# A change to a kernel

A Trainium2 kernel in raw Bass. Each change is traced through the code before it is run; then its result is given, and at the end why.

## The inputs

From the reference program:

~~~python
kernel_name = 'mk_xattn_ffn_d1_seqx_r4_4ec89c'
~~~

The reference program's inputs, by name, type and shape:

~~~text
x: float32 [16, 128, 256]
ctx_1024: float32 [16, 128, 256]
L0_xattn_q_w: float32 [256, 256]
L0_xattn_k_w: float32 [256, 256]
L0_xattn_norm_w: float32 [256]
L0_xattn_gate_w: float32 [256, 256]
L0_xattn_gate_b: float32 [256]
L0_ffn_combine_weights: float32 [2048, 8]
L0_ffn_top_idx: int32 [512, 8]
L0_ffn_W1: float32 [8, 256, 1024]
L0_ffn_b1: float32 [8, 1024]
L0_ffn_W2: float32 [8, 1024, 256]
L0_ffn_b2: float32 [8, 256]
~~~

## The kernel

This version passes the check below. Parts that the changes do not touch are left out, as marked.

~~~python
import concourse.bass as bass
from concourse import mybir
from contextlib import ExitStack
def build_xattn_moe(nc, x_in, ctx_in, q_w, k_w, norm_w, gate_w, gate_b, comb_w, top_idx, W1, b1, W2, b2, out):
    F32, F32R, BF16, I32, U32 = (mybir.dt.float32, mybir.dt.float32r, mybir.dt.bfloat16,
                                 mybir.dt.int32, mybir.dt.uint32)
    ALU, ACT = mybir.AluOpType, mybir.ActivationFunctionType
    ds = bass.ds
    P = 128
    NB, S, H = x_in.shape
    N = NB * S
    KH = H // P
    NPAIR = NB // 2
    SCALE = float(H) ** -0.5
    C, NE = top_idx.shape
    FF = W1.shape[2]
    NF = FF // P
    NT = C // P
    ROW = H + NE
    LN_EPS, RMS_EPS = 1e-5, 1e-6
    PIECE = 512
    W1C = KH * FF
    WC = W1C + NF * H
    X_GROUPS = ((0, 2), (2, 4), (4, 10), (10, NB))
    IDX_PARTS = 8
    NCH = 4
    CH = WC // NCH
    DUP = 1024.0
    SKIP = 4096.0
# ... lines 30 to 35 stand in the diff
        def sb(name, shape, dt=F32):
            return ctx.enter_context(nc.sbuf_tensor(name, shape, dt))
        def sem(name):
            return ctx.enter_context(nc.semaphore(name))
        rows_dram = nc.dram_tensor("token_rows", [N, ROW], F32, kind="Internal").ap()
        ident = sb("ident", [P, P])
        causal = sb("causal", [P, 2 * S])
        norm_w_bc = sb("norm_w_bc", [P, 2 * H])
        norm_wT = sb("norm_wT", [P, KH])
        gate_b_bc = sb("gate_b_bc", [P, H])
        M_hi = sb("M_hi", [P, KH, H], F32R)
        M_lo = sb("M_lo", [P, KH, H], F32R)
        gateT_hi = sb("gateT_hi", [P, KH, H], F32R)
        gateT_lo = sb("gateT_lo", [P, KH, H], F32R)
        bias_rows = sb("bias_rows", [NE * NF, P])
        biasT = sb("biasT", [P, NE * NF])
# ... lines 52 to 57 left out
        idx_all = sb("idx_all", [P, NT, NE], I32)
        idx_f = sb("idx_f", [P, NT * NE])
        idx_rows = sb("idx_rows", [P, C * NE], I32)
# ... lines 61 to 76 left out
        hnT_hi = sb("hnT_hi", [P, 2, KH, 2 * S], F32R)
        hnT_lo = sb("hnT_lo", [P, 2, KH, 2 * S], F32R)
# ... lines 79 to 81 left out
        x2 = sb("x2", [P, 2, 2, H])
        xn2 = sb("xn2", [P, 2, 2, H])
# ... lines 84 to 86 left out
        rinv = sb("rinv", [P, 2])
# ... lines 88 to 90 left out
        rstd2 = sb("rstd2", [P, 2, 2])
        shift2 = sb("shift2", [P, 2, 2])
        w_raw = sb("w_raw", [P, WC])
        w_hi = sb("w_hi", [P, 2, WC], F32R)
        w_lo = sb("w_lo", [P, 2, WC], F32R)
        x_hi = sb("x_hi", [P, 2, KH, C], F32R)
        x_lo = sb("x_lo", [P, 2, KH, C], F32R)
        g_hi_own = sb("g_hi", [P, 2, C], F32R)
        g_lo_own = sb("g_lo", [P, 2, C], F32R)
        junk = sb("junk", [P, C], BF16)
        total = sb("total", [P, NT])
# ... lines 102 to 107 stand in the diff
            .rearrange("p (t c) -> p t c", t=NT)
        b2_bc = hn_cnat[:, :, :].rearrange("p a c -> p (a c)")
        g32 = keysT[:, :, :, :, :].rearrange("p s f k c -> p (s f) (k c)")
        g_hi = [g_hi_own[:, 0, :], g_hi_own[:, 1, :]] + [m[:, :, :].rearrange("p k h -> p (k h)") for m in (M_hi, M_lo)]
# ... lines 112 to 117 stand in the diff
        ps_q = banks[2][:, :].rearrange("p (k t) -> p k t", k=KH)
        ps_log = [banks[3][:, 0:2 * S], banks[4][:, 0:2 * S]]
# ... lines 120 to 130 stand in the diff
        gatew_in = sem("gate_weight_loaded")
        nw_in = sem("norm_w_broadcast_loaded")
        gb_in = sem("gate_b_broadcast_loaded")
        nwT_in = sem("norm_w_by_partition_loaded")
        bias_in = sem("bias_loaded")
        b2_in = sem("b2_loaded")
        idx_in = sem("idx_loaded")
        idxrows_in = sem("idx_rows_loaded")
        comb_in = sem("combine_copied")
        w_in = [sem(f"w_chunk_loaded{c}") for c in range(NCH)]
        consts = sem("pool_constants")
        ident_rdy = sem("ident_ready")
        seen_rdy = sem("seen_weights_ready")
        warm_rdy = sem("warm_up_operand_ready")
        setup_mm = sem("setup_products")
        setup_ev = sem("setup_evacuated")
# ... lines 147 to 163 left out
        log_rdy = sem("masked_logits_max")
# ... lines 165 to 183 left out
        shift_rdy = sem("x2_shift_ready")
        xn_rdy = sem("xn2_ready")
        x2_out = [sem(f"x2_stored{s}") for s in range(2)]
        xn_out = [sem(f"xn2_stored{s}") for s in range(2)]
        whi_rdy = sem("w_hi_ready")
        wlo0_rdy = sem("expert0_w_lo_ready")
# ... lines 190 to 195 stand in the diff
        xhi_rdy = sem("x_hi_ready")
        xlo_rdy = sem("x_lo_ready")
        up_mm = sem("up_product")
        g_rdy = sem("gelu_done")
        last_g_half = sem("last_gelu_first_half")
        last_glo_half = sem("last_g_lo_first_half")
        glo_rdy = sem("g_lo_ready")
# ... lines 203 to 213 left out
        def each_item(eng, body):
# ... lines 215 to 218 left out
            body(LAST, 1, 3)
        def each_pair(eng, body):
# ... lines 221 to 224 left out
            body(LAST - 2, 1, 2)
            body(LAST - 1, 0, 3)
            body(LAST, 1, 3)
        def has_second_next(pair):
# ... lines 229 to 252 stand in the diff
            return isinstance(item, int) and item == LAST
        def w_chunk(e, c):
            if c < KH:
                return W1[ds(e, 1), c * P:(c + 1) * P, :].rearrange("e p f -> p (e f)")
            t = NF // (NCH - KH)
            return W2[ds(e, 1), (c - KH) * t * P:(c - KH + 1) * t * P, :].rearrange("e (f p) d -> p (e f) d", p=P)
        def w_chunk_dst(c):
            dst = w_raw[:, c * CH:(c + 1) * CH]
            return dst if c < KH else dst.rearrange("p (f d) -> p f d", d=H)
        @block.sync
        def _(sp):
            x_v = x_in.rearrange("b s h -> s b h")
            c_v = ctx_in.rearrange("b s h -> s b h")
            def row_broadcast(dst, vec):
                n = vec.shape[0]
                return sp.dma_start(dst, vec.rearrange("(a h) -> a h", a=1).broadcast_to([P, n]))
# ... lines 269 to 282 left out
            for n in range(2):
                row_broadcast(norm_w_bc[:, n * H:(n + 1) * H], norm_w).then_inc(nw_in, 16)
# ... lines 285 to 287 left out
            load_x(3, 10, NB)
            for c in range(NCH):
                sp.dma_start(w_chunk_dst(c), w_chunk(0, c)).then_inc(w_in[c], 16)
            sp.dma_start(bias_rows[:, :], b1.rearrange("e (f p) -> (e f) p", p=P)).then_inc(bias_in, 16)
            sp.dma_start(idx_all[:, :, :], top_idx.rearrange("(p t) e -> p t e", t=NT)).then_inc(idx_in, 16)
            sp.dma_start(rows_dram[:, H:ROW], comb_w).then_inc(comb_in, 16)
            out_v = out.rearrange("b s h -> s b h")
            rows_v = rows_dram.rearrange("(b s) r -> s b r", s=S)
            def load_lists(part):
                n = C * NE // IDX_PARTS
                row_broadcast(idx_rows[:, part * n:(part + 1) * n],
# ... lines 299 to 304 stand in the diff
                sp.wait_ge(x2_rdy, r + 1)
                sp.dma_start(out_v[:, 2 * r:2 * r + 2, :], x2[:, r % 2, :, :]).then_inc(x2_out[r % 2], 16)
# ... lines 307 to 312 stand in the diff
                        sp.dma_start(rows_v[:, 2 * r + b, 0:H], xn2[:, r % 2, b, :]).then_inc(xn_out[r % 2], 16)
# ... lines 314 to 324 stand in the diff
            sp.wait_ge(pv_mm, NPAIR)
            row_broadcast(b2_bc, b2.rearrange("e h -> (e h)")).then_inc(b2_in, 16)
            with sp.Fori(2, NE) as e:
                for c in range(NCH):
                    sp.wait_ge(wlo_rdy, 8 * e - 16 + 2 * c + 2)
                    sp.dma_start(w_chunk_dst(c), w_chunk(e, c)).then_inc(w_in[c], 16)
        @block.gpsimd
        def _(pool):
            g = nc.gpsimd
            g.memset(junk[:, :], 0.0).then_inc(warm_rdy, 1)
            g.memset(ident[:, :], 0.0).then_inc(consts, 1)
            g.memset(half_neg[:, :, :], -0.5).then_inc(consts, 1)
            g.memset(causal[:, :], 0.0).then_inc(consts, 1)
            pool.wait_ge(consts, 3)
            g.affine_select(out=ident[:, :], in_=ident[:, :], compare_op=ALU.not_equal, fill=1.0, base=0,
# ... lines 340 to 345 stand in the diff
                    .then_inc(pow_rdy, 1)
            def hn_shifts(b0, b1_, powers):
                pool.wait_ge(pow_rdy, powers)
                g.tensor_tensor(hn_shift[:, b0:b1_], neg_mean[:, b0:b1_], pow_out[:, 1, b0:b1_], ALU.mult)\
                    .then_inc(hs_rdy, 1)
            def normed_rows(p, s):
                pool.wait_ge(hn_rdy, 2 * p + 2)
# ... lines 353 to 358 stand in the diff
            normed_rows(0, 0)
# ... lines 360 to 365 stand in the diff
                g.tensor_tensor(w_lo[:, 0, col], w_raw[:, col], w_hi[:, 0, col].bitcast(F32), ALU.subtract)\
                    .then_inc(wlo0_rdy, 1)
            def attention(p, s, use):
                pool.wait_ge(h_rdy, 2 * p + 2)
                g.tensor_tensor(x_plus_h[:, s, :], x_all[:, ds(p * (2 * H), 2 * H)],
                                h[:, s, :, :].rearrange("p b h -> p (b h)"), ALU.add).then_inc(xh_rdy, 1)
                if is_first(p):
# ... lines 373 to 375 left out
                if not is_last(p):
                    if not is_first(p):
# ... lines 378 to 383 stand in the diff
                else:
# ... lines 385 to 407 stand in the diff
            def gather_sums(e):
                for t in range(NT):
                    g.indirect_dma_start(accg[:, t, :], None, flat, list_of(e, t)).then_inc(acc_in, 16)
            def scatter_sums(e):
                for t in range(NT):
                    pool.wait_ge(new_rdy, NT * e + t + 1)
# ... lines 414 to 426 stand in the diff
                    scatter_sums(e - 1)
                    pool.wait_ge(scat, 16 * NT * e)
                    take_waits(pool)
                gather_sums(e)
                if e + 2 < NE:
# ... lines 432 to 434 left out
            for e in range(NE):
                expert(e, e % 2)
            scatter_sums(LAST)
            pool.wait_ge(scat, 16 * NT * NE)
        @block.scalar
        def _(act):
# ... lines 441 to 457 left out
            def M_high(m):
                act.wait_ge(setup_mm, m + 1)
                a.activation(M_hi[:, m, :], ps_log[m], ACT.Copy, scale=norm_wT[:, m:m + 1]).then_inc(setup_ev, 1)
            act.wait_ge(warm_rdy, 1)
            a.activation(rinv[:, :], junk[:, 0:2], ACT.Copy, scale=1.0)
# ... lines 463 to 469 left out
            act.wait_ge(setup_mm, 3)
            a.copy(gateT_hi[:, :, :], ps_gate).then_inc(setup_ev, 1)
            hn_transposed(1, 1)
            normed_transposed(1, 1)
            def normalised_x2(r, s, use):
# ... lines 475 to 482 stand in the diff
                act.wait_ge(n_rdy, p - 1)
                act.wait_ge(hn_rdy, 2 * p)
                act.wait_ge(hs_rdy, 1 if isinstance(p, int) else 2)
                for b in range(2):
                    a.activation(hn[:, s, b, :], x_all[:, ds((2 * p + b) * H, H)], ACT.Identity,
                                 bias=hn_shift[:, ds(2 * p + b, 1)], scale=pow_out[:, 1, ds(2 * p + b, 1)])\
                        .then_inc(hn_rdy, 1)
            def expert0_hi(p):
                col = ds(p * PIECE, PIECE)
                a.copy(w_hi[:, 0, col], w_raw[:, col]).then_inc(whi_rdy, 1)
            def attention(p, s, use):
                for b in range(2):
                    act.wait_ge(neg_rdy, 2 * p + b + 1)
                    a.activation(probs[:, b, :], probs[:, b, :], ACT.Exp, bias=neg_mx[:, b:b + 1], scale=SCALE,
# ... lines 497 to 502 stand in the diff
                    normed_transposed(p + 2, s)
                act.wait_ge(gate_rdy, 2 * p + 2)
                a.activation(gate_t, gate_t, ACT.Tanh, scale=0.5).then_inc(tanh_rdy, 1)
                if not is_last(p):
                    query(p + 1)
                    context_transposed(p + 1, 1 - s)
                if is_first(p):
                    for c in range(NCH):
# ... lines 511 to 559 stand in the diff
        def _(dve):
            v = nc.vector
# ... lines 562 to 571 left out
            def x_variances(b0, b1_):
                dve.wait_ge(x_steps, steps[0])
                v.tensor_scalar(neg_mean[:, b0:b1_], mv[:, b0:b1_, 0], -1.0, None, ALU.mult)
                v.tensor_scalar(pow_in[:, 0, b0:b1_], mv[:, b0:b1_, 1], LN_EPS, None, ALU.add)
# ... lines 576 to 619 left out
            h_rows(1, 1, False)
            x_rms(0, 4, 2)
# ... lines 622 to 627 stand in the diff
            def finish_diff(p, s):
                for b in range(2):
# ... lines 630 to 632 left out
                    v.scalar_tensor_tensor(diff[:, b, :], ps_pv[:, b, :], rinv[:, b:b + 1], h[:, s, b, :],
                                           ALU.mult, ALU.subtract).then_inc(diff_rdy, 1)
            def mix(p):
# ... lines 636 to 638 left out
                v.scalar_tensor_tensor(d, gate_t, 1.0, d, ALU.add, ALU.mult).then_inc(mix_rdy, 1)
# ... lines 640 to 657 left out
            def shift(r, s):
                dve.wait_ge(rstd_rdy, r + 1)
                v.scalar_tensor_tensor(shift2[:, s, :], mv2[:, s, :, 0], -1.0, rstd2[:, s, :], ALU.mult, ALU.mult)\
                    .then_inc(shift_rdy, 1)
            def attention(p, s, use):
# ... lines 663 to 708 left out
                v.reciprocal(rinv[:, :], rsum[:, :]).then_inc(ri_rdy, 1)
                if is_first(p):
                    x_rms(4, 10, 4)
                    dve.wait_ge(x_steps, steps[0])
                elif not is_last(p):
                    shift(p - 1, 1 - s)
                    dve.wait_ge(pow_rdy, 5)
            each_pair(dve, attention)
            dve.wait_ge(idx_in, 16)
            v.tensor_copy(idx_f[:, :], idx_all[:, :, :].rearrange("p t e -> p (t e)")).then_inc(idx_rdy, 1)
            last_s = (NPAIR - 1) % 2
            def last_pair_mixed(b):
                if b == 0:
                    dve.wait_ge(last_pv_half, 1)
                else:
# ... lines 724 to 729 stand in the diff
                dve.wait_ge(last_steps, 2 * b + 2)
                v.scalar_tensor_tensor(x2[:, last_s, b, :], diff[:, b, :], 0.5, x_plus_h[:, last_s, b * H:(b + 1) * H],
                                       ALU.mult, ALU.add).then_inc(last_half if b == 0 else x2_rdy, 1)
            def last_pair_variance(b):
                if b == 0:
                    dve.wait_ge(last_half, 1)
                else:
                    dve.wait_ge(x2_rdy, NPAIR)
                v.bn_stats(bn6b[:, b, :], x2[:, last_s, b, :]).then_inc(st2, 1)
                dve.wait_ge(st2, 4 * LAST + 2 * b + 1)
                v.bn_aggr(mv2[:, last_s, b, :], bn6b[:, b, :]).then_inc(st2, 1)
                dve.wait_ge(st2, 4 * LAST + 2 * b + 2)
                v.tensor_scalar(var_eps[:, last_s, b:b + 1], mv2[:, last_s, b, 1:2], LN_EPS, None, ALU.add)\
                    .then_inc(ve_rdy, 1)
            def last_pair_shift(b):
                dve.wait_ge(rstd_rdy, NPAIR + b)
                v.scalar_tensor_tensor(shift2[:, last_s, b:b + 1], mv2[:, last_s, b, 0:1], -1.0,
                                       rstd2[:, last_s, b:b + 1], ALU.mult, ALU.mult).then_inc(shift_rdy, 1)
            dve.wait_ge(mix_rdy, NPAIR - 1)
            dve.wait_ge(ri_rdy, NPAIR)
            dve.wait_ge(tanh_rdy, NPAIR)
            dve.wait_ge(xh_rdy, NPAIR)
# ... lines 752 to 779 stand in the diff
                for t in tiles:
                    v.scalar_tensor_tensor(accg[:, t, :], b2_bc[:, ds(e * H, H)], factor[:, t:t + 1], accg[:, t, :],
                                           ALU.mult, ALU.add).then_inc(accb_rdy, 1)
            def new_sums(e, tiles):
                dve.wait_ge(accb_rdy, NT * e + NT)
                for t in tiles:
                    dve.wait_ge(out_mm, NT * e + t + 1)
                    v.scalar_tensor_tensor(newrow[:, t, :], ps_down[t], factor[:, t:t + 1],
                                           accg[:, t, :], ALU.mult, ALU.add).then_inc(new_rdy, 1)
            TOTALS_AT = (1, 2, 3, 4)
            rows_by_expert = idx_rows[:, :].rearrange("p (c e) -> p e c", e=NE)
            def slot_total(e, t):
                v.scalar_tensor_tensor(junk[:, :], rows_by_expert[:, ds(e, 1), :].rearrange("p a c -> p (a c)"),
# ... lines 793 to 805 stand in the diff
                                dve.wait_ge(g_rdy, steps_until(e))
# ... lines 807 to 820 stand in the diff
                        v.tensor_tensor(w_lo[:, 1 - s, col], w_raw[:, col], w_hi[:, 1 - s, col].bitcast(F32),
                                        ALU.subtract).then_inc(wlo_rdy, 1)
                        if part == 5:
                            x_lo_part(e + 1, 1 - s)
                    if part in TOTALS_AT:
                        n = TOTALS_AT.index(part)
                        if is_first(e) and n == 0:
                            dve.wait_ge(idxrows_in, 16 * IDX_PARTS)
                            dve.wait_ge(idx_rdy, 1)
                            dve.wait_ge(seen_rdy, NT)
                        if not is_first(e):
# ... lines 832 to 857 left out
        def _(pe):
            t_ = nc.tensor
            def keep_warm(n):
                for _ in range(n):
                    t_.matmul(banks[5][:, :], junk[:, 0:P], junk[:, :], start=True, stop=True)
# ... lines 863 to 879 left out
            def three_passes(dst, lhs_hi, lhs_lo, rhs_hi, rhs_lo, first, last_one):
                t_.matmul(dst, lhs_hi, rhs_hi, start=first, stop=False)
                t_.matmul(dst, lhs_hi, rhs_lo, start=False, stop=False)
                return t_.matmul(dst, lhs_lo, rhs_hi, start=False, stop=last_one)
# ... lines 884 to 904 left out
            for k in range(KH):
                for o in range(KH):
                    last = t_.transpose(ps_gate[:, k, o * P:(o + 1) * P], wts[:, 2, o, k * P:(k + 1) * P], ident[:, :])
            last.then_inc(setup_mm, 1)
            hn_transposes(1, 1)
            def attention(p, s, use):
                pe.wait_ge(q_ev, p + 1)
                pe.wait_ge(cT_ev, p + 1)
                for b in range(2):
                    if not is_first(p):
                        pe.wait_ge(log_rdy, 2 * p - 1 + b)
                    for k in range(KH):
                        last = t_.matmul(ps_log[b], qT[:, k, b * S:(b + 1) * S], keysT[:, s, b, k, :],
                                         start=(k == 0), stop=(k == KH - 1))
                    last.then_inc(log_mm, 1)
                if is_first(p):
# ... lines 921 to 923 left out
                for b in range(2):
                    c = slice(b * S, (b + 1) * S)
                    for k in range(KH):
                        last = three_passes(ps_gate[:, b, :], hnT_hi[:, s, k, c], hnT_lo[:, s, k, c],
                                            gateT_hi[:, k, :], gateT_lo[:, k, :], k == 0, k == KH - 1)
                last.then_inc(gate_mm, 1)
                if has_second_next(p):
# ... lines 931 to 936 stand in the diff
                        last = t_.transpose(ps_pT[:, b, j, :], probs[:, b, j * S:(j + 1) * S], ident[:, :])
# ... lines 938 to 943 stand in the diff
                    pe.wait_ge(diff_rdy, 2 * p)
                for b in range(2):
                    for j in range(2):
                        values = normed if j == 0 else cnat
                        last = t_.matmul(ps_pv_last[b] if is_last(p) else ps_pv[:, b, :], probsT[:, b, j, :],
                                         values[:, s, b, :], start=(j == 0), stop=(j == 1))
# ... lines 950 to 958 stand in the diff
                for k in range(KH):
                    for t in range(NT):
                        last = t_.transpose(ps_xT[k][:, t * P:(t + 1) * P], xg[:, s, t, k * P:(k + 1) * P], ident[:, :])
                    last.then_inc(xT_mm, 1)
            def w_lo_wait(e, pieces):
                if is_first(e):
# ... lines 965 to 1004 stand in the diff
                        pe.wait_ge(new_rdy, NT * e - NT + t + 1)
                    g = slice(t * P, (t + 1) * P)
                    c = slice(W1C + f * H, W1C + (f + 1) * H)
                    last = three_passes(ps_down[t], g_hi[f % NG][:, g], g_lo[f % NG][:, g], w_hi[:, s, c],
# ... lines 1009 to 1048 stand in the diff
    import numpy as _np
    import concourse.bacc as _bacc
# ... lines 1051 to 1062 left out
~~~

## The check

Each version is built for the chip and then run in the instruction-level simulator with its race detector on. The run must end, and the outputs must be finite and agree with the reference within bounds. A version can fail by a data race, a semaphore race, a deadlock, NaN or inf, wrong values, a read of memory that it has not written, or a refusal by the build. The simulator fills memory that was never written with NaN and refuses most reads of bytes that still belong to an earlier tile.

## Change 1, to the kernel above

~~~diff
--- before.py
+++ after.py
@@ -30,6 +30,8 @@
     MASKED = -1e30
     LAST = 7
     NG = 4
+    EARLY_PAIRS = NPAIR - 3
+    EARLY = 2 * EARLY_PAIRS
     assert NPAIR == LAST + 1 and NE == LAST + 1
     ctx = ExitStack()
     with ctx:
@@ -102,6 +104,9 @@
         factor = sb("factor", [P, NT])
         skip_f = sb("skip_f", [P, NT])
         sidx = sb("sidx", [P, NT], I32)
+        tok_i = sb("tok_i", [P, NB - EARLY], I32)
+        tok_f = sb("tok_f", [P, NB - EARLY])
+        table_junk = sb("table_junk", [P, 2])
         xg = x_all[:, 0:2 * NT * ROW].rearrange("p (s t r) -> p s t r", s=2, t=NT)
         accg = x_all[:, 2 * NT * ROW:2 * NT * ROW + NT * H].rearrange("p (t h) -> p t h", h=H)
         seen = normed[:, :, :, :].rearrange("p s b h -> p (s b h)").bitcast(BF16)\
@@ -112,6 +117,9 @@
         g_lo = [g_lo_own[:, 0, :], g_lo_own[:, 1, :]] + [m[:, :, :].rearrange("p k h -> p (k h)")
                                                          for m in (gateT_hi, gateT_lo)]
         newrow = h[:, :, :, :].rearrange("p s b h -> p (s b) h")
+        onehot = w_hi[:, 1, 0:(NB - EARLY) * C].rearrange("p (b c) -> p b c", c=C)
+        late_hi = [M_hi[:, :, :], gateT_hi[:, :, :], hnT_hi[:, 0, :, :]]
+        late_lo = [M_lo[:, :, :], gateT_lo[:, :, :], hnT_lo[:, 0, :, :]]
         banks = [ctx.enter_context(nc.psum_tensor(f"bank{i}", [P, 512], F32)) for i in range(8)]
         ps_hnT = banks[0][:, :].rearrange("p (k b t) -> p k b t", k=KH, b=2)
         ps_cT = banks[1][:, :].rearrange("p (k b t) -> p k b t", k=KH, b=2)
@@ -120,11 +128,10 @@
         ps_gate = banks[5][:, :].rearrange("p (b t) -> p b t", b=2)
         ps_pT = banks[6][:, :].rearrange("p (b j s) -> p b j s", b=2, j=2)
         ps_pv = banks[7][:, :].rearrange("p (b t) -> p b t", b=2)
-        ps_pv_last = [banks[7][:, 0:H], banks[2][:, 0:H]]
+        ps_pv_last = [banks[7][:, 0:H], banks[4][:, 0:H]]
         ps_up = banks[0:2]
         ps_xT = banks[2:4]
         ps_down = [b[:, 0:H] for b in banks[4:8]]
-        ps_xT0 = [[banks[2 + 4 * half + k][:, 0:C // 2] for k in range(KH)] for half in range(2)]
         x_in_s = [sem(f"x_loaded{g}") for g in range(4)]
         c_in_s = [sem(f"ctx_loaded{s}") for s in range(2)]
         wts_in = sem("qk_weights_loaded")
@@ -190,6 +197,11 @@
         wlo_rdy = sem("w_lo_ready")
         xg_in = [sem(f"rows_gathered{s}") for s in range(2)]
         first_rows_in = [sem(f"first_rows_gathered{t}") for t in range(NT)]
+        zeros_in = sem("late_rows_zeroed")
+        tok_rdy = sem("late_token_numbers")
+        onehot_rdy = sem("one_hot_ready")
+        late_hi_rdy = sem("late_rows_high")
+        late_lo_rdy = sem("late_rows_low")
         acc_in = sem("sums_gathered")
         scat = sem("sums_scattered")
         xT_mm = sem("rows_transposed")
@@ -229,24 +241,14 @@
             return not isinstance(pair, int) or pair + 2 < NPAIR
         def has_third_next(pair):
             return not isinstance(pair, int) or pair + 3 < NPAIR
-        def steps_of(e):
-            if is_first(e):
-                return [(0, 0), (1, 0), (0, 1), (1, 1)] + [(f, None) for f in range(2, NF)]
-            return [(f, None) for f in range(NF)]
         def steps_before(e):
-            return 0 if is_first(e) else NF * e + 2
+            return NF * e
         def steps_until(e):
-            return NF * e + NF + 2
-        def side_work(e, j):
-            if is_first(e):
-                return {0: None, 1: 0, 2: None, 3: 1}.get(j, j - 2)
-            return j
-        def step_slots(half):
-            return slice(0, C) if half is None else slice(half * C // 2, (half + 1) * C // 2)
-        def step_tiles(half):
-            return range(NT) if half is None else range(half * NT // 2, (half + 1) * NT // 2)
+            return NF * e + NF
+        def half_slots(half):
+            return slice(half * C // 2, (half + 1) * C // 2)
         def x_parts_before(e):
-            return 0 if is_first(e) else KH * e + KH
+            return KH * e
         def is_first(item):
             return isinstance(item, int) and item == 0
         def is_last(item):
@@ -299,6 +301,10 @@
                               top_idx.rearrange("c e -> (c e)")[part * n:(part + 1) * n]).then_inc(idxrows_in, 16)
             load_lists(0)
             load_lists(1)
+            sp.wait_ge(ident_rdy, 2)
+            zeros = causal[:, S:2 * S].rearrange("p (b c) -> p b c", b=1).broadcast_to([P, NB - EARLY, S])
+            for j in range(KH):
+                sp.dma_start(rows_v[:, EARLY:NB, j * S:(j + 1) * S], zeros).then_inc(zeros_in, 16)
             sp.wait_ge(pv_mm, 1)
             load_ctx(2)
             for r in range(NPAIR):
@@ -307,6 +313,9 @@
                 if r + 3 < NPAIR:
                     sp.wait_ge(pv_mm, r + 2)
                     load_ctx(r + 3)
+                if r == EARLY_PAIRS:
+                    for t in range(NT):
+                        sp.wait_ge(first_rows_in[t], 16)
                 if r == LAST:
                     for b in range(2):
                         sp.wait_ge(xn_rdy, 2 * r + b + 1)
@@ -314,11 +323,9 @@
                 else:
                     sp.wait_ge(xn_rdy, 2 * r + 2)
                     sp.dma_start(rows_v[:, 2 * r:2 * r + 2, 0:H], xn2[:, r % 2, :, :]).then_inc(xn_out[r % 2], 16)
-                if r + 2 < IDX_PARTS:
-                    load_lists(r + 2)
-                if r == NPAIR - 1:
-                    for t in range(NT):
-                        sp.wait_ge(first_rows_in[t], 16)
+                if 2 * r + 3 < IDX_PARTS:
+                    load_lists(2 * r + 2)
+                    load_lists(2 * r + 3)
                 if r % 2 == 1:
                     sp.wait_ge(wlo0_rdy, r + 1)
                     sp.dma_start(w_chunk_dst(r // 2), w_chunk(1, r // 2)).then_inc(w_in[r // 2], 16)
@@ -340,6 +347,7 @@
                             pattern=[[-1, P]], channel_multiplier=1).then_inc(ident_rdy, 1)
             g.affine_select(out=causal[:, 0:S], in_=causal[:, 0:S], compare_op=ALU.is_ge, fill=MASKED, base=0,
                             pattern=[[-1, S]], channel_multiplier=1).then_inc(ident_rdy, 1)
+            g.iota(tok_i[:, :], pattern=[[S, NB - EARLY]], base=EARLY * S, channel_multiplier=1).then_inc(tok_rdy, 1)
             def x_powers(b0, b1_, n):
                 pool.wait_ge(st_x, n)
                 g.tensor_tensor(pow_out[:, :, b0:b1_], pow_in[:, :, b0:b1_], half_neg[:, :, b0:b1_], ALU.pow)\
@@ -353,6 +361,7 @@
                 g.tensor_tensor(normed[:, s, :, :].rearrange("p b h -> p (b h)"),
                                 hn[:, s, :, :].rearrange("p b h -> p (b h)"), norm_w_bc[:, :], ALU.mult)\
                     .then_inc(n_rdy, 1)
+            idx = bass.IndirectOffsetOnAxis
             x_powers(0, 2, 1)
             x_powers(2, 4, 2)
             pool.wait_ge(nw_in, 32)
@@ -360,6 +369,23 @@
             def rstd(r, s):
                 pool.wait_ge(ve_rdy, r + 1)
                 g.tensor_tensor(rstd2[:, s, :], var_eps[:, s, :], half_neg[:, 0, 0:2], ALU.pow).then_inc(rstd_rdy, 1)
+            first_list = idx_rows[:, :].rearrange("p (q t e) -> p e t q", t=NT, e=NE)[:, 0, :, :]
+            def one_hot(b):
+                g.tensor_scalar(onehot[:, b - EARLY, :].rearrange("p (t q) -> p t q", t=NT), first_list,
+                                tok_f[:, b - EARLY:b - EARLY + 1], None, ALU.is_equal).then_inc(onehot_rdy, 1)
+            def first_late_low():
+                pool.wait_ge(late_hi_rdy, 1)
+                pool.wait_ge(xn_rdy, 2 * EARLY_PAIRS + 2)
+                g.tensor_tensor(late_lo[0], xn2[:, EARLY_PAIRS % 2, :, :], late_hi[0].bitcast(F32), ALU.subtract)\
+                    .then_inc(late_lo_rdy, 1)
+            def gather_first_rows():
+                pool.wait_ge(comb_in, 16)
+                pool.wait_ge(idx_in, 16)
+                pool.wait_ge(zeros_in, 16 * KH)
+                for s in range(2):
+                    pool.wait_ge(xn_out[s], 16 + 16 * ((EARLY_PAIRS + 1 - s) // 2))
+                for t in range(NT):
+                    g.indirect_dma_start(xg[:, 0, t, :], None, rows_dram, list_of(0, t)).then_inc(first_rows_in[t], 16)
             def expert0_lo(p):
                 pool.wait_ge(whi_rdy, p + 1)
                 col = ds(p * PIECE, PIECE)
@@ -378,6 +404,17 @@
                         pool.wait_ge(pv_mm, p)
                         take_waits(pool)
                     normed_rows(p + 1, 1 - s)
+                if isinstance(p, int) and p == EARLY_PAIRS:
+                    pool.wait_ge(idxrows_in, 16 * IDX_PARTS)
+                    pool.wait_ge(tok_rdy, 2)
+                    for b in range(EARLY, EARLY + 4):
+                        one_hot(b)
+                if isinstance(p, int) and p == EARLY_PAIRS + 1:
+                    gather_first_rows()
+                if is_last(p):
+                    first_late_low()
+                    for b in range(EARLY + 4, NB):
+                        one_hot(b)
                 if is_first(p):
                     x_powers(10, NB, 4)
                     hn_shifts(10, NB, 5)
@@ -385,23 +422,22 @@
                     rstd(p - 1, 1 - s)
                 if not is_last(p):
                     expert0_lo(p)
+            def list_of(e, t):
+                return idx(idx_all[:, t, e:e + 1].bitcast(U32), 0)
             each_pair(pool, attention)
             def last_rstd(b):
                 pool.wait_ge(ve_rdy, NPAIR + b)
                 g.tensor_tensor(rstd2[:, 1, b:b + 1], var_eps[:, 1, b:b + 1], half_neg[:, 0, 0:1], ALU.pow)\
                     .then_inc(rstd_rdy, 1)
+            for b in range(2):
+                last_rstd(b)
             pool.wait_ge(pv_mm, NPAIR)
             g.memset(seen, 1.0).then_inc(consts, 1)
-            for b in range(2):
-                last_rstd(b)
             pool.wait_ge(consts, 4)
             for t in range(NT):
                 g.affine_select(out=seen[:, t, :], in_=seen[:, t, :], compare_op=ALU.is_ge, fill=DUP, base=-t,
                                 pattern=[[1, C]], channel_multiplier=-NT).then_inc(seen_rdy, 1)
-            idx = bass.IndirectOffsetOnAxis
             flat = out.rearrange("b s h -> (b s) h")
-            def list_of(e, t):
-                return idx(idx_all[:, t, e:e + 1].bitcast(U32), 0)
             def gather_rows(e, s):
                 for t in range(NT):
                     g.indirect_dma_start(xg[:, s, t, :], None, rows_dram, list_of(e, t)).then_inc(xg_in[s], 16)
@@ -414,13 +450,9 @@
                     take_waits(pool)
                     g.indirect_dma_start(flat, idx(sidx[:, t:t + 1].bitcast(U32), 0), newrow[:, t, :], None,
                                          bounds_check=N - 1, oob_is_err=False).then_inc(scat, 16)
-            pool.wait_ge(comb_in, 16)
             for s in range(2):
                 pool.wait_ge(xn_out[s], 16 * (NPAIR // 2) + 16 + 16 * s)
                 pool.wait_ge(x2_out[s], 16 * (NPAIR // 2) + 16)
-            pool.wait_ge(idx_in, 16)
-            for t in range(NT):
-                g.indirect_dma_start(xg[:, 0, t, :], None, rows_dram, list_of(0, t)).then_inc(first_rows_in[t], 16)
             gather_rows(1, 1)
             def expert(e, s):
                 if e > 0:
@@ -475,8 +507,6 @@
                 act.wait_ge(xn_out[s], 16 * use + 16)
                 act.wait_ge(shift_rdy, r + 1)
                 for b in range(2):
-                    if is_last(r):
-                        act.wait_ge(shift_rdy, NPAIR + b)
                     a.activation(xn2[:, s, b, :], x2[:, s, b, :], ACT.Identity, bias=shift2[:, s, b:b + 1],
                                  scale=rstd2[:, s, b:b + 1]).then_inc(xn_rdy, 1)
             def hn_rows(p, s):
@@ -497,6 +527,10 @@
                                  accum_out=rsum[:, b:b + 1]).then_inc(exp_rdy, 1)
                 if has_second_next(p):
                     hn_transposed(p + 2, s)
+                if is_last(p):
+                    expert0_hi(p)
+                    act.wait_ge(setup_mm, 4)
+                    a.copy(biasT[:, :], banks[0][:, 0:NE * NF]).then_inc(setup_ev, 1)
                 act.wait_ge(pT_mm, p + 1)
                 a.copy(probsT, ps_pT).then_inc(pT_ev, 1)
                 if has_second_next(p):
@@ -511,49 +545,51 @@
                         act.wait_ge(w_in[c], 16)
                 if not is_last(p):
                     expert0_hi(p)
+                if is_last(p):
+                    a.activation(table_junk[:, :], junk[:, 0:2], ACT.Gelu_apprx_tanh)
                 if not is_first(p):
                     normalised_x2(p - 1, 1 - s, use if s == 1 else use - 1)
+                if isinstance(p, int) and p > EARLY_PAIRS:
+                    late_high(p - 1, 1 - s)
                 if has_third_next(p):
                     hn_rows(p + 3, 1 - s)
+            def late_high(p, s):
+                act.wait_ge(xn_rdy, 2 * p + 2)
+                a.copy(late_hi[p - EARLY_PAIRS], xn2[:, s, :, :]).then_inc(late_hi_rdy, 1)
             each_pair(act, attention)
-            normalised_x2(LAST, 1, 3)
-            expert0_hi(NPAIR - 1)
-            act.wait_ge(setup_mm, 4)
-            a.copy(biasT[:, :], banks[0][:, 0:NE * NF]).then_inc(setup_ev, 1)
+            act.wait_ge(xn_out[1], 16 * 3 + 16)
+            act.wait_ge(late_lo_rdy, 1)
+            act.wait_ge(shift_rdy, NPAIR)
+            a.activation(xn2[:, 1, 0, :], x2[:, 1, 0, :], ACT.Identity, bias=shift2[:, 1, 0:1], scale=rstd2[:, 1, 0:1])\
+                .then_inc(xn_rdy, 1)
+            for b in range(2):
+                act.wait_ge(shift_rdy, NPAIR + b)
+                a.activation(late_hi[2][:, b, :], x2[:, 1, b, :], ACT.Identity, bias=shift2[:, 1, b:b + 1],
+                             scale=rstd2[:, 1, b:b + 1]).then_inc(late_hi_rdy, 1)
             def x_hi_part(e, s):
                 for k in range(KH):
                     act.wait_ge(xT_mm, x_parts_before(e) + k + 1)
                     a.copy(x_hi[:, s, k, :], ps_xT[k][:, :]).then_inc(xhi_rdy, 1)
-            def first_x_hi(half):
-                for k in range(KH):
-                    act.wait_ge(xT_mm, KH * half + k + 1)
-                    a.copy(x_hi[:, 0, k, step_slots(half)], ps_xT0[half][k]).then_inc(xhi_rdy, 1)
-            a.activation(rinv[:, :], junk[:, 0:2], ACT.Gelu_apprx_tanh)
-            first_x_hi(0)
+            x_hi_part(0, 0)
             def expert(e, s, use):
-                for j, (f, half) in enumerate(steps_of(e)):
-                    c = step_slots(half)
-                    act.wait_ge(up_mm, steps_before(e) + j + 1)
+                for f in range(NF):
+                    act.wait_ge(up_mm, steps_before(e) + f + 1)
                     bias = biasT[:, ds(e * NF + f, 1)]
-                    if is_last(e) and j == NF - 1:
+                    if is_last(e) and f == NF - 1:
                         for part in range(2):
-                            c = step_slots(part)
-                            a.activation(g32[:, f % NG, c], ps_up[j % 2][:, c], ACT.Gelu_apprx_tanh, bias=bias)
-                            a.activation(g_hi[f % NG][:, c], ps_up[j % 2][:, c], ACT.Gelu_apprx_tanh, bias=bias)\
+                            c = half_slots(part)
+                            a.activation(g32[:, f % NG, c], ps_up[f % 2][:, c], ACT.Gelu_apprx_tanh, bias=bias)
+                            a.activation(g_hi[f % NG][:, c], ps_up[f % 2][:, c], ACT.Gelu_apprx_tanh, bias=bias)\
                                 .then_inc(last_g_half if part == 0 else g_rdy, 1)
                         continue
-                    a.activation(g32[:, f % NG, c], ps_up[j % 2][:, c], ACT.Gelu_apprx_tanh, bias=bias)
-                    a.activation(g_hi[f % NG][:, c], ps_up[j % 2][:, c], ACT.Gelu_apprx_tanh, bias=bias)\
-                        .then_inc(g_rdy, 1)
-                    if is_first(e) and j == 1:
-                        first_x_hi(1)
-                    part = side_work(e, j)
-                    if part is not None and not is_last(e):
-                        if part % 2 == 0:
-                            act.wait_ge(w_in[part // 2], 16 * e + 32)
-                        col = slice(part * PIECE, (part + 1) * PIECE)
+                    a.activation(g32[:, f % NG, :], ps_up[f % 2][:, :], ACT.Gelu_apprx_tanh, bias=bias)
+                    a.activation(g_hi[f % NG], ps_up[f % 2][:, :], ACT.Gelu_apprx_tanh, bias=bias).then_inc(g_rdy, 1)
+                    if not is_last(e):
+                        if f % 2 == 0:
+                            act.wait_ge(w_in[f // 2], 16 * e + 32)
+                        col = slice(f * PIECE, (f + 1) * PIECE)
                         a.copy(w_hi[:, 1 - s, col], w_raw[:, col]).then_inc(whi_rdy, 1)
-                        if part == 4:
+                        if f == 4:
                             x_hi_part(e + 1, 1 - s)
             each_item(act, expert)
         @block.vector
@@ -622,6 +658,8 @@
             x_stats(4, 10, 2)
             x_variances(4, 10)
             dve.wait_ge(ident_rdy, 2)
+            dve.wait_ge(tok_rdy, 1)
+            v.tensor_copy(tok_f[:, :], tok_i[:, :]).then_inc(tok_rdy, 1)
             dve.wait_ge(setup_ev, 3)
             v.tensor_tensor(gateT_lo[:, :, :], ps_gate, gateT_hi[:, :, :].bitcast(F32), ALU.subtract)\
                 .then_inc(setup_lo, 1)
@@ -724,6 +762,8 @@
                     dve.wait_ge(pv_mm, NPAIR)
                 v.scalar_tensor_tensor(diff[:, b, :], ps_pv_last[b], rinv[:, b:b + 1], h[:, last_s, b, :],
                                        ALU.mult, ALU.subtract).then_inc(last_steps, 1)
+                if b == 0:
+                    shift(NPAIR - 2, 1 - last_s)
                 dve.wait_ge(last_steps, 2 * b + 1)
                 v.scalar_tensor_tensor(diff[:, b, :], gate_t[:, b * H:(b + 1) * H], 1.0, diff[:, b, :],
                                        ALU.add, ALU.mult).then_inc(last_steps, 1)
@@ -752,28 +792,33 @@
             dve.wait_ge(x2_out[last_s], 16 * (NPAIR // 2))
             last_pair_mixed(0)
             last_pair_variance(0)
-            shift(NPAIR - 2, 1 - last_s)
             last_pair_mixed(1)
             last_pair_shift(0)
             last_pair_variance(1)
+            dve.wait_ge(late_hi_rdy, 2)
+            v.tensor_tensor(late_lo[1], xn2[:, 1 - last_s, :, :], late_hi[1].bitcast(F32), ALU.subtract)\
+                .then_inc(late_lo_rdy, 1)
             last_pair_shift(1)
+            dve.wait_ge(shift_rdy, NPAIR + 1)
+            dve.wait_ge(xn_out[last_s], 16 * (NPAIR // 2))
+            v.tensor_scalar(xn2[:, last_s, 1, :], x2[:, last_s, 1, :], rstd2[:, last_s, 1:2], shift2[:, last_s, 1:2],
+                            ALU.mult, ALU.add).then_inc(xn_rdy, 1)
+            for b in range(2):
+                dve.wait_ge(late_hi_rdy, 3 + b)
+                dve.wait_ge(xn_rdy, 2 * LAST + 1 + b)
+                v.tensor_tensor(late_lo[2][:, b, :], xn2[:, last_s, b, :], late_hi[2][:, b, :].bitcast(F32),
+                                ALU.subtract).then_inc(late_lo_rdy, 1)
+            def x_lo_part(e, s):
+                for k in range(KH):
+                    dve.wait_ge(xhi_rdy, x_parts_before(e) + k + 1)
+                    v.tensor_tensor(x_lo[:, s, k, :], ps_xT[k][:, :], x_hi[:, s, k, :].bitcast(F32), ALU.subtract)\
+                        .then_inc(xlo_rdy, 1)
+            x_lo_part(0, 0)
             last_piece = slice((NPAIR - 1) * PIECE, NPAIR * PIECE)
             dve.wait_ge(whi_rdy, NPAIR)
             dve.wait_ge(wlo0_rdy, NPAIR - 1)
             v.tensor_tensor(w_lo[:, 0, last_piece], w_raw[:, last_piece], w_hi[:, 0, last_piece].bitcast(F32),
                             ALU.subtract).then_inc(wlo0_rdy, 1)
-            def first_x_lo(half):
-                for k in range(KH):
-                    c = step_slots(half)
-                    dve.wait_ge(xhi_rdy, KH * half + k + 1)
-                    v.tensor_tensor(x_lo[:, 0, k, c], ps_xT0[half][k], x_hi[:, 0, k, c].bitcast(F32), ALU.subtract)\
-                        .then_inc(xlo_rdy, 1)
-            first_x_lo(0)
-            def x_lo_part(e, s):
-                for k in range(KH):
-                    dve.wait_ge(xhi_rdy, x_parts_before(e) + k + 1)
-                    v.tensor_tensor(x_lo[:, s, k, :], ps_xT[k][:, :], x_hi[:, s, k, :].bitcast(F32), ALU.subtract)\
-                        .then_inc(xlo_rdy, 1)
             def add_bias(e, tiles):
                 dve.wait_ge(acc_in, 16 * NT * (e + 1))
                 dve.wait_ge(fac_rdy, e + 1)
@@ -793,13 +838,13 @@
                                        idx_f[:, ds(t * NE + e, 1)], seen[:, t, :], ALU.is_equal, ALU.mult,
                                        accum_out=total[:, t:t + 1]).then_inc(tot_rdy, 1)
             def expert(e, s, use):
-                for j, (f, half) in enumerate(steps_of(e)):
-                    c = step_slots(half)
-                    if j == 1 and not is_first(e):
+                for f in range(NF):
+                    part = f
+                    if f == 1 and not is_first(e):
                         new_sums(e - 1, range(NT))
-                    if is_last(e) and j == NF - 1:
+                    if is_last(e) and f == NF - 1:
                         for part in range(2):
-                            c = step_slots(part)
+                            c = half_slots(part)
                             if part == 0:
                                 dve.wait_ge(last_g_half, 1)
                             else:
@@ -807,14 +852,9 @@
                             v.tensor_tensor(g_lo[f % NG][:, c], g32[:, f % NG, c], g_hi[f % NG][:, c].bitcast(F32),
                                             ALU.subtract).then_inc(last_glo_half if part == 0 else glo_rdy, 1)
                         continue
-                    dve.wait_ge(g_rdy, steps_before(e) + j + 1)
-                    v.tensor_tensor(g_lo[f % NG][:, c], g32[:, f % NG, c], g_hi[f % NG][:, c].bitcast(F32), ALU.subtract)\
+                    dve.wait_ge(g_rdy, steps_before(e) + f + 1)
+                    v.tensor_tensor(g_lo[f % NG], g32[:, f % NG, :], g_hi[f % NG].bitcast(F32), ALU.subtract)\
                         .then_inc(glo_rdy, 1)
-                    if is_first(e) and j == 1:
-                        first_x_lo(1)
-                    part = side_work(e, j)
-                    if part is None:
-                        continue
                     if not is_last(e):
                         col = slice(part * PIECE, (part + 1) * PIECE)
                         dve.wait_ge(whi_rdy, 8 * e + 8 + part + 1)
@@ -931,6 +971,14 @@
                     hn_transposes(p + 2, s)
                 if not is_last(p):
                     context_transposes(p + 1, 1 - s, use if s == 0 else use + 1)
+                if is_last(p):
+                    pe.wait_ge(bias_in, 16)
+                    t_.transpose(banks[0][:, 0:NE * NF], bias_rows[:, :], ident[0:NE * NF, 0:NE * NF])\
+                        .then_inc(setup_mm, 1)
+                    pe.wait_ge(log_rdy, 2 * NPAIR)
+                    pe.wait_ge(onehot_rdy, NB - EARLY)
+                    pe.wait_ge(late_hi_rdy, 1)
+                    late_rows(0, 0, late_hi, True)
                 pe.wait_ge(exp_rdy, 2 * p + 2)
                 for b in range(2):
                     for j in range(2):
@@ -938,6 +986,8 @@
                 last.then_inc(pT_mm, 1)
                 if not is_last(p):
                     query(p + 1, 1 - s)
+                else:
+                    late_rows(0, 1, late_hi)
                 pe.wait_ge(pT_ev, p + 1)
                 pe.wait_ge(n_rdy, p + 1)
                 if not is_first(p):
@@ -950,9 +1000,34 @@
                     if is_last(p) and b == 0:
                         last.then_inc(last_pv_half, 1)
                 last.then_inc(pv_mm, 1)
+            def late_rows(n, b, part, first=False, last_one=False):
+                for k in range(KH):
+                    last = t_.matmul(ps_xT[k][:, :], part[n][:, b, k * P:(k + 1) * P], onehot[:, 2 * n + b, :],
+                                     start=first, stop=last_one)
+                    if last_one:
+                        last.then_inc(xT_mm, 1)
             each_pair(pe, attention)
-            pe.wait_ge(bias_in, 16)
-            t_.transpose(banks[0][:, 0:NE * NF], bias_rows[:, :], ident[0:NE * NF, 0:NE * NF]).then_inc(setup_mm, 1)
+            for t in range(NT):
+                pe.wait_ge(first_rows_in[t], 16)
+                for k in range(KH):
+                    t_.matmul(ps_xT[k][:, t * P:(t + 1) * P], xg[:, 0, t, k * P:(k + 1) * P], ident[:, :],
+                              start=False, stop=False)
+            pe.wait_ge(late_lo_rdy, 1)
+            for b in range(2):
+                late_rows(0, b, late_lo)
+            pe.wait_ge(late_hi_rdy, 2)
+            for b in range(2):
+                late_rows(1, b, late_hi)
+            pe.wait_ge(late_hi_rdy, 3)
+            late_rows(2, 0, late_hi)
+            pe.wait_ge(late_lo_rdy, 2)
+            for b in range(2):
+                late_rows(1, b, late_lo)
+            pe.wait_ge(late_hi_rdy, 4)
+            late_rows(2, 1, late_hi)
+            for b in range(2):
+                pe.wait_ge(late_lo_rdy, 3 + b)
+                late_rows(2, b, late_lo, last_one=b == 1)
             def rows_transposed(e, s, rounds):
                 pe.wait_ge(xg_in[s], 16 * NT * rounds)
                 pe.wait_ge(xlo_rdy, x_parts_before(e))
@@ -965,40 +1040,37 @@
                     pe.wait_ge(wlo0_rdy, pieces)
                 else:
                     pe.wait_ge(wlo_rdy, 8 * e - 8 + pieces)
-            def up(e, s, j):
-                f, half = steps_of(e)[j]
-                cols = step_slots(half)
-                if not (is_first(e) and j < 2):
-                    pe.wait_ge(g_rdy, steps_before(e) + j - 1)
-                dst = ps_up[j % 2][:, cols]
+            def up(e, s, f):
+                if not (is_first(e) and f < 2):
+                    pe.wait_ge(g_rdy, steps_before(e) + f - 1)
+                dst = ps_up[f % 2][:, :]
                 if f == 0:
                     w_lo_wait(e, 4)
                     for k in range(KH):
                         c = slice(k * FF, k * FF + P)
-                        pe.wait_ge(xhi_rdy, x_parts_before(e) + KH * (half or 0) + k + 1)
-                        t_.matmul(dst, w_hi[:, s, c], x_hi[:, s, k, cols], start=(k == 0), stop=False)
-                        t_.matmul(dst, w_lo[:, s, c], x_hi[:, s, k, cols], start=False, stop=False)
+                        pe.wait_ge(xhi_rdy, x_parts_before(e) + k + 1)
+                        t_.matmul(dst, w_hi[:, s, c], x_hi[:, s, k, :], start=(k == 0), stop=False)
+                        t_.matmul(dst, w_lo[:, s, c], x_hi[:, s, k, :], start=False, stop=False)
                     for k in range(KH):
-                        pe.wait_ge(xlo_rdy, x_parts_before(e) + KH * (half or 0) + k + 1)
-                        last = t_.matmul(dst, w_hi[:, s, k * FF:k * FF + P], x_lo[:, s, k, cols], start=False,
+                        pe.wait_ge(xlo_rdy, x_parts_before(e) + k + 1)
+                        last = t_.matmul(dst, w_hi[:, s, k * FF:k * FF + P], x_lo[:, s, k, :], start=False,
                                          stop=(k == KH - 1))
                     last.then_inc(up_mm, 1)
                     return
                 for k in range(KH):
                     c = slice(k * FF + f * P, k * FF + (f + 1) * P)
-                    last = three_passes(dst, w_hi[:, s, c], w_lo[:, s, c], x_hi[:, s, k, cols], x_lo[:, s, k, cols],
+                    last = three_passes(dst, w_hi[:, s, c], w_lo[:, s, c], x_hi[:, s, k, :], x_lo[:, s, k, :],
                                         k == 0, k == KH - 1)
                 last.then_inc(up_mm, 1)
-            def down(e, s, j):
-                f, half = steps_of(e)[j]
+            def down(e, s, f):
                 if f == 0:
                     w_lo_wait(e, 8)
-                by_halves = is_last(e) and j == -1
+                by_halves = is_last(e) and f == NF - 1
                 if by_halves:
                     pe.wait_ge(last_glo_half, 1)
                 else:
-                    pe.wait_ge(glo_rdy, steps_before(e) + j + 1 if j >= 0 else steps_until(e) + j + 1)
-                for t in step_tiles(half):
+                    pe.wait_ge(glo_rdy, steps_before(e) + f + 1)
+                for t in range(NT):
                     if by_halves and t == NT // 2:
                         pe.wait_ge(glo_rdy, steps_until(e))
                     if f == 0 and not is_first(e):
@@ -1009,40 +1081,23 @@
                                         w_lo[:, s, c], f == 0, f == NF - 1)
                     if f == NF - 1:
                         last.then_inc(out_mm, 1)
-            for s in range(2):
-                pe.wait_ge(xn_out[s], 16 * (NPAIR // 2) + 16 + 16 * s)
-            keep_warm(8)
-            for t in range(NT):
-                pe.wait_ge(first_rows_in[t], 16)
-                half, col = t // (NT // 2), t % (NT // 2) * P
-                for k in range(KH):
-                    last = t_.transpose(ps_xT0[half][k][:, col:col + P], xg[:, 0, t, k * P:(k + 1) * P], ident[:, :])
-                    if t % (NT // 2) == NT // 2 - 1:
-                        last.then_inc(xT_mm, 1)
-                if t % 2 == 0:
-                    keep_warm(2 - t // 2)
-                if t == NT // 2 - 1:
-                    up(0, 0, 0)
-                    up(0, 0, 1)
             def expert(e, s, use):
-                if is_first(e):
-                    down(e, s, 0)
-                    up(e, s, 2)
-                else:
-                    up(e, s, 0)
-                    down(e - 1, 1 - s, -2)
-                    up(e, s, 1)
-                    down(e - 1, 1 - s, -1)
-                    up(e, s, 2)
-                    down(e, s, 0)
-                for j in range(3, len(steps_of(e))):
-                    if side_work(e, j) == 4 and not is_last(e):
+                up(e, s, 0)
+                if not is_first(e):
+                    down(e - 1, 1 - s, NF - 2)
+                up(e, s, 1)
+                if not is_first(e):
+                    down(e - 1, 1 - s, NF - 1)
+                up(e, s, 2)
+                down(e, s, 0)
+                for f in range(3, NF):
+                    if f == 4 and not is_last(e):
                         rows_transposed(e + 1, 1 - s, use + 1)
-                    up(e, s, j)
-                    down(e, s, j - 2)
+                    up(e, s, f)
+                    down(e, s, f - 2)
             each_item(pe, expert)
-            down(LAST, 1, -2)
-            down(LAST, 1, -1)
+            down(LAST, 1, NF - 2)
+            down(LAST, 1, NF - 1)
 _INS = ['x', 'ctx_1024', 'L0_xattn_q_w', 'L0_xattn_k_w', 'L0_xattn_norm_w', 'L0_xattn_gate_w', 'L0_xattn_gate_b',
         'L0_ffn_combine_weights', 'L0_ffn_top_idx', 'L0_ffn_W1', 'L0_ffn_b1', 'L0_ffn_W2', 'L0_ffn_b2']
 def kernel(**inputs):
~~~

### Trace

1. The hunks, in order:
- Constants `EARLY_PAIRS` = 5 and `EARLY` = 10.
- New tiles `tok_i`, `tok_f`, `table_junk`.
- Views: `onehot` on `w_hi[:, 1]`; `late_hi`/`late_lo` on M, gateT and hnT slot 0.
- `ps_pv_last[1]` moves from bank 2 to bank 4, and `ps_xT0` goes.
- Five semaphores are added.
- The step helpers drop the halves.
- SP: zero DMAs, a wait for the first gather at r = 5, and list loads two per round.
- Pool: iota, one-hots, `first_late_low`, the gather at p = 6, and reordered rstd.
- ACT: the expert 0 piece and `biasT` move into p = 7; `late_high`, and a split last pair.
- DVE: `tok_f`, an earlier `shift(6)`, the last `xn2` half, `late_lo`, `x_lo_part(0, 0)`.
- PE: the bias transpose and `late_rows` in p = 7, then accumulated row products and simpler expert loops.

2. Shapes. `M_hi[:, m, :]` is filled from `ps_log[m]`, so 2*S = H. The KH zero DMAs of S columns imply KH*S = H, and P = 128 gives S = 128, H = 256, KH = 2. NPAIR = 8 gives NB = 16. A full bank of slots gives C = 512 and NT = 4. `onehot` takes 6*512 = 3072 of the 4096 columns of `w_hi[:, 1]`. New SBUF is 24 + 24 + 8 bytes of data per partition, so a space sum is unnecessary.

3. Do the one-hot columns line up? `idx_all` is "(p t) e", so slot column t*128+q is list entry q*4+t. `first_list` rearranges (q t e) to [t, q] at e = 0, which is the same. The token number is 1280 + 128*i + p, matching row (b s) with b = 10 + i. `late_rows(n, b)` uses `onehot[:, 2 * n + b]` for pairs 5, 6, 7. Hi and lo each cover all six b values. Aligned.

4. Accumulation in banks 2 and 3. `late_rows(0, 0, late_hi, True)` writes all 512 columns with start, once per bank. Every later matmul has start False, including the fp32 `xg` by `ident` products. The Trainium skill's PSUM page says the first matmul clears the bits and the rest add where they are set. The last call has stop, giving `xT_mm` = 2, and `x_parts_before(1)` = 2 agrees. Bank 2 was evacuated before `q_ev` 8. Bank 3's logits are done at `log_rdy` 16, and the same wait frees bank 4 for `ps_pv_last[1]`.

5. Are gathered late rows zero? The source `causal[:, S:2 * S]` is memset, and `affine_select` touches only 0:S; SP waits `ident_rdy` 2. The gather waits `zeros_in` 32 and `comb_in`. It also waits `xn_out[0]` 16+48 = 64 and `xn_out[1]` 16+32 = 48. The passing final waits, 80 and 96, against 4 and 5 stores imply the same initial 16. SP holds the r = 5 row store until all `first_rows_in` reach 16, so no late row lands early.

6. Could that hold deadlock? The gather sits in Pool p = 6 and needs the row stores for r ≤ 4. Those need ACT p = 5, and SP issues them before r = 5. Pool p = 5 needs `idxrows_in` 128: lists 0 and 1, then 2..7 at r = 0, 1, 2. PE p = 7 needs one-hots that Pool issues after `late_hi_rdy` 1, from ACT p = 6. No cycle appears.

7. Reused SBUF. ACT writes `M_hi` at p = 6 after its own `query(7)`; the body of that is left out, but it evacuates the last product that uses M. `gateT_hi` is written at p = 7 after `gate_rdy` 16. The gather writes `x_all` columns 0..1055, whose pairs were consumed by `hn_rdy` 16. `w_hi[:, 1]` is overwritten only after `up_mm` 1, behind all late products in PE order. These hold.

8. `late_lo_rdy` has two writers, Pool (first) and DVE (second to fourth). Could DVE's increment meet PE's wait for 1? DVE's needs `late_hi_rdy` 2, hence ACT `normalised_x2(6)`, hence `shift_rdy` 7, hence `rstd_rdy` 7. Pool issues `rstd(6)` after `first_late_low`, and each core finishes its share of one before the next. So Pool's increment comes first. The same chain protects `xn2[:, 1]` from being overwritten before Pool reads it.

9. `tok_rdy`: DVE waits for 1 before raising 2. `wlo0_rdy`: DVE waits for 7 before raising 8. Both are serialized explicitly.

10. `xn_rdy` now also has two writers. Pairs 0 to 6 bring it to 14, all from ACT. ACT then writes `xn2[:, 1, 0, :]` after `xn_out[1]` 64, `late_lo_rdy` 1 and `shift_rdy` 8, and increments. DVE writes `xn2[:, last_s, 1, :]` after `shift_rdy` 9 and `xn_out[1]` 64, and increments. SP does `sp.wait_ge(xn_rdy, 2 * r + b + 1)`: 15 for b = 0, 16 for b = 1, and stores that half each time.

11. Is DVE's increment ordered behind ACT's? Going back along DVE: `late_hi_rdy` 2 is ACT's `late_high(6)`, before ACT's last `xn2` write. `shift_rdy` 9 is DVE's own, from `rstd_rdy` 9 on Pool, from `ve_rdy` 9 on DVE. `xn_out[1]` 64 is the r = 5 store. None follows ACT's b = 0 write. The waits `late_hi_rdy` 3 and `xn_rdy` 15 come only after DVE has incremented.

12. In the other direction, ACT's last wait on DVE before its b = 0 write is for `shift_rdy` 8. With ACT late, DVE moves `xn_rdy` 14 to 15, and SP passes the b = 0 wait and stores `xn2[:, 1, 0, :]` while ACT has yet to write it. ACT's head start of one variance chain is timing, not an edge. Previously ACT made both increments in order.

13. DVE's own wait for `xn_rdy` 15 sits behind `late_hi_rdy` 3, which follows ACT's write, so only SP's wait is exposed. Remaining moves: `biasT` is read from bank 0 before `late_hi_rdy` 4, which PE waits for before `up(0, 0, 0)`. Bank 4 is read by DVE before any `glo_rdy`, so `down` is safe.

14. Forecast: arithmetic, zeroing and bank moves hold. The wait for `xn_rdy` 15 can be met by either of two unordered increments, from ACT or DVE. The race detector should report that as a semaphore race; the matching data race on `xn2` is its consequence.

Verdict before the run: it fails with a semaphore race (chance of passing: 8 in 100).

### Result

The version failed with a semaphore race.

~~~text
SemaphoreRace: DVE (I-1839) increments semaphore 164:xn2_ready from 15 to 16 and is not ordered after SP (I-136)'s wait for it >= 15, which can be met by Activation (I-1015) (incremented it to 15) and also by this update: on hardware the wait may pass after either.
~~~

## Trying a fix

Step 12 found this fault. Semaphore 164, `xn2_ready`, is `xn_rdy`; I-136 is SP's b = 0 wait for 15, I-1015 ACT's b = 0 increment, and DVE's I-1839 its b = 1 `tensor_scalar`. DVE's increment must follow ACT's; a DVE wait for 15 supplies that and keeps the split.

~~~diff
--- before.py
+++ after.py
@@ -801,4 +801,5 @@
             last_pair_shift(1)
             dve.wait_ge(shift_rdy, NPAIR + 1)
+            dve.wait_ge(xn_rdy, 2 * LAST + 1)
             dve.wait_ge(xn_out[last_s], 16 * (NPAIR // 2))
             v.tensor_scalar(xn2[:, last_s, 1, :], x2[:, last_s, 1, :], rstd2[:, last_s, 1:2], shift2[:, last_s, 1:2],
~~~

DVE's increment now follows the ACT increment that SP's wait for 15 counts, so it cannot stand in for it. ACT's half needs only `shift_rdy` 8, `late_lo_rdy` 1 and `xn_out[1]` 64, all raised without the delayed DVE instruction, so no cycle forms. No count changes. The two writers of `late_lo_rdy` stay ordered through `rstd(6)`. The remaining risk is a second fault in the new row products or in left-out lines that this race hid. Chance of passing: 82 in 100.

The patched version passed the check.

The run confirms the cure in the simulator; the patched version was not run on a chip. Both writers and the split stay. Given up is the overlap of DVE's half 1 `tensor_scalar` with ACT's half 0, which share no bytes. "DVE's increment must follow ACT's" is too strong: ordering it after SP's wait, or a semaphore per half, would also do. The loop's b = 0 wait for `xn_rdy` is now redundant.

## Why change 1 failed

The rule behind the message: an increment that can stand in for one that a wait counts must be ordered after that wait or after the counted increments. Before change 1, ACT made both increments in queue order, so the first meant half 0 was written.

A chip could be harmed too: with ACT late, SP could store pair 5's old half into `rows_dram`, where later experts gather it. That is read from the code.

The trace in hindsight. Steps 10 to 12 decided it, and they hold. The patched version leaves the zeroed late rows, one-hot products, bank moves and shared `late_lo_rdy` untouched, so the simulator accepts those parts together; that says nothing of the chip. Step 7 on `query(7)` and step 4 on `log_rdy` 16 rested partly on left-out lines. Step 14's data race on `xn2` follows from the same unordered wait; no message names it, and in the patched version SP's wait for 15 does order that store behind ACT's write.

To carry over. When part of a split result moves to another engine but keeps the shared counter, check each intermediate wait value: some edge must order the second engine's increment after that wait or after the increments it counts, or each part needs its own semaphore.
